# Rebalancing the pipelined step loop: query/key split remainder and routing counts onto the vector engine, second layernorm output a step later, an earlier score/turn/exp pair

A Trainium2 kernel in raw Bass, reviewed for correctness before it was run.

## The reference

~~~python
import numpy as np
import jax
import jax.numpy as jnp
def _softmax(x, axis=-1):
    return jax.nn.softmax(x, axis=axis)
def _gelu(x):
    return jax.nn.gelu(x, approximate=True)
def _silu(x):
    return jax.nn.silu(x)
def _sigmoid(x):
    return jax.nn.sigmoid(x)
def _layernorm(x, axis=-1, eps=1e-05):
    m = jnp.mean(x, axis=axis, keepdims=True)
    v = jnp.var(x, axis=axis, keepdims=True)
    return (x - m) / jnp.sqrt(v + eps)
def _scatter_add(tgt, idx, src, axis=0):
    return tgt.at[idx].add(src)
def _segment_sum(src, seg, n):
    return jax.ops.segment_sum(src, seg, n)
kernel_name = 'mk_lm_tower_d1_tok_ids512_r4_d8cc5d'
def setup_inputs(seed: int=0):
    np.random.seed(seed)
    _w = jnp.asarray
    def _rec_inputs():
        import jax
        import jax.numpy as jnp
        _rk = jax.random.key(seed)
        x = jax.random.randint(jax.random.fold_in(_rk, 1), (32, 256), 0, 125, jnp.int32)
        return x
    x = _rec_inputs()
    def _L0_tok_setup():
        import jax, jax.numpy as jnp
        import numpy as np
        VOCAB = 125
        DIM = 128
        CONTEXT = 2
        GROUPS = DIM // 4
        key = jax.random.key(seed)
        k1, k2, k3 = jax.random.split(key, 3)
        y = jax.random.randint(k1, (64, 512), 0, VOCAB, dtype=jnp.int64)
        emb_table = jax.random.normal(k2, (VOCAB, DIM), dtype=jnp.float32)
        conv_w = jax.random.normal(k3, (DIM, DIM // GROUPS, CONTEXT), dtype=jnp.float32) * 0.1
        return {'y': y, 'emb_table': emb_table, 'conv_w': conv_w}
    _L0_tok_all = _L0_tok_setup()
    _L0_tok_in = {k: v for k, v in _L0_tok_all.items() if k in ('emb_table', 'conv_w')}
    del _L0_tok_all
    def _L0_attn_setup():
        import jax, jax.numpy as jnp
        import numpy as np
        NUM_HEADS = 8
        WINDOW = 64
        key = jax.random.key(seed)
        k1, k2, k3, k4, k5 = jax.random.split(key, 5)
        B, T, D = (1, 1024, 128)
        x = jax.random.normal(k1, (B, T, D), dtype=jnp.float32)
        Wq = jax.random.normal(k2, (D, D), dtype=jnp.float32) * D ** (-0.5)
        Wk = jax.random.normal(k3, (D, D), dtype=jnp.float32) * D ** (-0.5)
        Wv = jax.random.normal(k4, (D, D), dtype=jnp.float32) * D ** (-0.5)
        rel_pos_bias = jax.random.normal(k5, (1, NUM_HEADS, 2 * WINDOW - 1), dtype=jnp.float32)
        return {'x': x, 'Wq': Wq, 'Wk': Wk, 'Wv': Wv, 'rel_pos_bias': rel_pos_bias}
    _L0_attn_all = _L0_attn_setup()
    _L0_attn_in = {k: v for k, v in _L0_attn_all.items() if k in ('Wq', 'Wk', 'Wv', 'rel_pos_bias')}
    del _L0_attn_all
    def _L0_ffn_setup():
        import jax, jax.numpy as jnp
        import numpy as np
        TOP_K = 2
        key = jax.random.key(seed)
        k1, k2, k3, k4 = jax.random.split(key, 4)
        B, S, D, F, E = (4, 128, 128, 512, 16)
        hidden_states = jax.random.normal(k1, (B, S, D), dtype=jnp.float32)
        gate_weight = jax.random.normal(k2, (E, D), dtype=jnp.float32) * 0.02
        w1 = jax.random.normal(k3, (E, F, D), dtype=jnp.float32) * 0.02
        w2 = jax.random.normal(k4, (E, D, F), dtype=jnp.float32) * 0.02
        return {'hidden_states': hidden_states, 'gate_weight': gate_weight, 'w1': w1, 'w2': w2}
    _L0_ffn_all = _L0_ffn_setup()
    _L0_ffn_in = {k: v for k, v in _L0_ffn_all.items() if k in ('gate_weight', 'w1', 'w2')}
    del _L0_ffn_all
    return {'x': x, 'L0_tok_emb_table': _L0_tok_in['emb_table'], 'L0_tok_conv_w': _L0_tok_in['conv_w'], 'L0_attn_Wq': _L0_attn_in['Wq'], 'L0_attn_Wk': _L0_attn_in['Wk'], 'L0_attn_Wv': _L0_attn_in['Wv'], 'L0_attn_rel_pos_bias': _L0_attn_in['rel_pos_bias'], 'L0_ffn_gate_weight': _L0_ffn_in['gate_weight'], 'L0_ffn_w1': _L0_ffn_in['w1'], 'L0_ffn_w2': _L0_ffn_in['w2']}
def reference(x, L0_tok_emb_table, L0_tok_conv_w, L0_attn_Wq, L0_attn_Wk, L0_attn_Wv, L0_attn_rel_pos_bias, L0_ffn_gate_weight, L0_ffn_w1, L0_ffn_w2):
    import jax
    import jax.numpy as jnp
    def _L0_tok_ref(y, emb_table, conv_w):
        import jax, jax.numpy as jnp
        import numpy as np
        VOCAB = 125
        DIM = 128
        CONTEXT = 2
        GROUPS = DIM // 4
        mask = y >= 0
        emb = emb_table[jnp.clip(y, 0)] * mask[..., None].astype(emb_table.dtype)
        x = jnp.transpose(emb, (0, 2, 1))
        x = jnp.pad(x, ((0, 0), (0, 0), (CONTEXT - 1, 0)))
        out = jax.lax.conv_general_dilated(x, conv_w, window_strides=(1,), padding='VALID', dimension_numbers=('NCH', 'OIH', 'NCH'), feature_group_count=GROUPS)
        out = jnp.transpose(out, (0, 2, 1))
        return jax.nn.relu(out)
    def _L0_attn_ref(x, Wq, Wk, Wv, rel_pos_bias):
        import jax, jax.numpy as jnp
        import numpy as np
        NUM_HEADS = 8
        WINDOW = 64
        B, T, D = x.shape
        H = NUM_HEADS
        hd = D // H
        scale = hd ** (-0.5)
        q = (x @ Wq.T).reshape(B, T, H, hd).transpose(0, 2, 1, 3)
        k = (x @ Wk.T).reshape(B, T, H, hd).transpose(0, 2, 1, 3)
        v = (x @ Wv.T).reshape(B, T, H, hd).transpose(0, 2, 1, 3)
        pos = jnp.arange(T)
        rel = jnp.clip(pos[:, None] - pos[None, :], -(WINDOW - 1), WINDOW - 1) + (WINDOW - 1)
        bias = rel_pos_bias[0][:, rel]
        scores = jnp.einsum('bhid,bhjd->bhij', q, k) * scale + bias[None]
        attn = jax.nn.softmax(scores, axis=-1)
        out = jnp.einsum('bhij,bhjd->bhid', attn, v)
        return out.transpose(0, 2, 1, 3).reshape(B, T, D)
    def _L0_ffn_ref(hidden_states, gate_weight, w1, w2):
        import jax, jax.numpy as jnp
        import numpy as np
        TOP_K = 2
        B, S, D = hidden_states.shape
        E = gate_weight.shape[0]
        x = hidden_states.reshape(-1, D)
        gate_logits = x @ gate_weight.T
        top_vals, top_idx = jax.lax.top_k(gate_logits, TOP_K)
        routing_w = jax.nn.softmax(top_vals, axis=-1)
        mask = jnp.any(top_idx[:, :, None] == jnp.arange(E)[None, None, :], axis=1)
        h = jax.nn.silu(jnp.einsum('td,efd->tef', x, w1))
        counts = jnp.sum(mask, axis=0)
        h_sum = jnp.einsum('tef,te->ef', h, mask.astype(h.dtype))
        h_mean = h_sum / jnp.maximum(counts, 1)[:, None].astype(h.dtype)
        y_mean = jnp.einsum('ef,edf->ed', h_mean, w2)
        y_mean = jnp.where((counts > 0)[:, None], y_mean, 0.0)
        out = jnp.einsum('tk,tkd->td', routing_w, y_mean[top_idx])
        return out.reshape(B, S, D)
    h = _L0_tok_ref(x, L0_tok_emb_table, L0_tok_conv_w)
    h = h + _L0_attn_ref(_layernorm(h, axis=-1), L0_attn_Wq, L0_attn_Wk, L0_attn_Wv, L0_attn_rel_pos_bias)
    h = h + _L0_ffn_ref(_layernorm(h, axis=-1), L0_ffn_gate_weight, L0_ffn_w1, L0_ffn_w2)
    return h
_drawn_inputs = setup_inputs
def setup_inputs(seed=0):
    import zlib
    import numpy as np
    out = dict(_drawn_inputs(seed))
    spreads = {}
    factors = {}
    for name, (base, spread) in spreads.items():
        noise = np.random.default_rng([zlib.crc32(name.encode()), seed]).standard_normal(out[name].shape)
        drawn = base * np.exp(spread * noise) if base else spread * noise
        out[name] = jnp.asarray(drawn.astype(out[name].dtype))
    for name, factor in factors.items():
        out[name] = (out[name] * factor).astype(out[name].dtype)
    return out
~~~

## The kernel before

This version passed the check below.

Parts that the change does not touch are left out, as marked.

~~~python
from contextlib import ExitStack
import concourse.bass as bass
from concourse import mybir
F32 = mybir.dt.float32
BF16 = mybir.dt.bfloat16
I32 = mybir.dt.int32
U32 = mybir.dt.uint32
ALU = mybir.AluOpType
ACT = mybir.ActivationFunctionType
AX = mybir.AxisListType
P = 128
BATCH, T, D = 32, 256, 128
NT = T // P
TILES = BATCH * NT
H, HD = 8, 16
VW = 32
VOCAB, CONTEXT, GROUP = 125, 2, 4
WINDOW = 64
NREL = 2 * WINDOW - 1
BIASW = NT * P + P
E, F = 16, 512
TOP_K = 2
CAP = BATCH * T + P
ZERO_ROW = E * CAP
BLOCKS = -(-(BATCH * T * TOP_K // P + E - 1) // 8) * 8
UNROLL = 8
AHEAD = 2
EPS = 1e-5
TURNS = BLOCKS // UNROLL
LOW = -3.0e38
TERMS = [(0, 0), (0, 1), (1, 0), (1, 1), (0, 2), (2, 0)]
KROWS = len(TERMS) * HD
POOL_CONSTANTS, DVE_CONSTANTS = 23, 16
FIRST_STEP, LAST_STEP = -5, BATCH + 2
# ... lines 35 to 52 left out
def tower_kernel(nc, x, emb, conv_w, wq, wk, wv, rel_bias, gate_w, w1, w2, out):
    with ExitStack() as ctx:
        def sb(name, shape, dt=F32):
            return ctx.enter_context(nc.sbuf_tensor(name, shape, dt))
        def pb(name, shape=(P, 512), dt=F32):
            return ctx.enter_context(nc.psum_tensor(name, list(shape), dt))
        def sem(name):
            return ctx.enter_context(nc.semaphore(name))
        expert_rows = nc.dram_tensor("expert_rows", (ZERO_ROW + P, D), F32)
        bias_rows = nc.dram_tensor("bias_rows", (H, 512), F32)
# ... lines 63 to 89 left out
        table = sb("table", [P, CONTEXT, D])
        bias_ext = sb("bias_ext", [H, 512])
        arena = sb("arena", [P, E * F])
        stack_cols = 2 * H * T // 2
        stack = [arena[0:KROWS, i * stack_cols:(i + 1) * stack_cols].bitcast(BF16).rearrange(
            "p (s h t) -> p s h t", s=2, h=H) for i in range(2)]
        bias_at, full_at = 2 * stack_cols, 2 * stack_cols + H * BIASW
        bias_flat = arena[:, bias_at:full_at]
        bias = bias_flat.rearrange("p (h u) -> p h u", h=H)
        qk_full = [arena[:, full_at + i * 2 * T:full_at + (i + 1) * 2 * T].rearrange(
            "p (s t) -> p s t", s=2) for i in range(2)]
        w2_nat = arena[:, :].rearrange("p (e f) -> p e f", e=E)
        w1_in = [sb(f"w1_in{i}", [P, 2, D]) for i in range(2)]
        w1T = sb("w1T", [P, E * F])
        tok = [sb(f"tok{i}", [P, T], I32) for i in range(2)]
        onehot = [sb(f"onehot{i}", [P, 1 + T]) for i in range(2)]
        hres = sb("hres", [P, TILES, D])
        stats = [sb(f"stats{i}", [P, NT, 6]) for i in range(2)]
        moments = [sb(f"moments{i}", [P, NT, 2]) for i in range(2)]
        var_eps = [sb(f"var_eps{i}", [P, NT]) for i in range(2)]
        rstd = [sb(f"rstd{i}", [P, NT]) for i in range(2)]
        xn = [sb(f"xn{i}", [P, NT, D]) for i in range(2)]
        xnT = [sb(f"xnT{i}", [P, T]) for i in range(2)]
        qk_rest = sb("qk_rest", [P, 2, T])
        qk_part = [sb(f"qk_part{i}", [P, 2, 3, T], BF16) for i in range(2)]
        v_op = [sb(f"v_op{i}", [P, NT, H, VW]) for i in range(4)]
        scored = sb("scored", [P, 2, H, NT * T])
        row_max = [sb(f"row_max{i}", [P, NT, H]) for i in range(2)]
        max_parts = [sb(f"max_parts{i}", [P, NT, 2 * H], BF16) for i in range(2)]
        maxT = [sb(f"maxT{i}", [P, T], BF16) for i in range(2)]
# ... lines 120 to 184 left out
        up_ps = ps_score + ps_turn
        turn_ps = [bank[:, 0:P] for bank in (bank_a, bank_b, bank_c, ps_val)]
        names = """plan_done padded block_turned result_done stored sums_zero gap_exp_done gate_mm gateT_done up_mm
        summed silu_done plan_dve plan_ready plan_mm count_mm gates_done blockT_done spread_mm y_done y_wide_done y_mm
        y_block_done mix_mm weights_in small_in bias_in bias_row bias_wide const_pool const_dve setup_pe setup_dve table_done
        bias_ps bias_done w2_in zero_row_out onehot_done embed_mm relu_done stat_dve rstd_pool xn_done xnT_mm xnT_done
        w1_mm w1_done qk_mm part1_done full_done split_pool part2_done v_mm v_done scores_mm scored_dve
        max_split max_mm maxT_done turned_mm exp_done val_mm oT_done o_mm o_chain o_norm_done hres_done
        ln2_dve rstd2_pool xn2_done xn2T_mm xn2T_done logit_mm route_dve gap_done chosen_kept count_pool rank_mm slot_dve""".split()
        S = {n: sem(n) for n in names}
        tok_in = [sem(f"tok_in{i}") for i in range(2)]
        w1_loaded = [sem(f"w1_loaded{i}") for i in range(2)]
        scattered = [sem(f"scattered{i}") for i in range(2)]
        block_in = [sem(f"block_in{i}") for i in range(UNROLL)]
        stacked = [sem(f"stacked{i}") for i in range(2)]
        STAT, SPLIT, LN2, RSTD2, ROUTE, COUNT, SLOT = 4, 2, 4, 2, 8, 2, 4
        SP, PE, DVE = mybir.EngineType.SP, mybir.EngineType.PE, mybir.EngineType.DVE
        def plan_values(engine, at, largest_value):
            values = []
            for half in range(UNROLL // 4):
                _, four = nc.values_load_multi_w_load_instructions(
                    plan_i[0:1, bass.ds(at + 4 * half, 4)], engines=[engine], min_val=0, max_val=largest_value,
# ... lines 207 to 209 left out
        def route_logits(v, b):
            if b.live:
                v.wait_ge(S["logit_mm"], b.n + 1)
                v.tensor_copy(logits[:, :, :].rearrange("p t e -> p (t e)"), logit_ps).then_inc(S["route_dve"], 1)
        def route_largest(v, b):
            if b.live:
                v.wait_ge(S["route_dve"], ROUTE * b.n + 1)
                for t in range(NT):
                    v.max(largest[:, t, :], logits[:, t, :]).then_inc(S["route_dve"], 1)
        def route_index(v, b):
            if b.live:
                v.wait_ge(S["route_dve"], ROUTE * b.n + 1 + NT)
                for t in range(NT):
                    v.max_index(largest_at[:, t, :], largest[:, t, :], logits[:, t, :]).then_inc(S["route_dve"], 1)
        def route_choice(v, b):
            if b.live:
                v.wait_ge(S["route_dve"], ROUTE * b.n + 1 + 2 * NT)
                wait(v, S["chosen_kept"], b.n - 1)
                wait(v, S["slot_dve"], SLOT * b.n - SLOT)
                for k in range(TOP_K):
                    at = largest_at[:, :, k:k + 1].broadcast_to([P, NT, E])
                    ex = expert_f[:, :].unsqueeze(1).broadcast_to([P, NT, E])
                    v.tensor_tensor(chosen[b.par][:, k, :, :], ex, at, ALU.is_equal).then_inc(S["route_dve"], 1)
                v.tensor_tensor(gap_all[:, bass.ds(NT * b.n, NT)].unsqueeze(2), largest[:, :, 1:2],
                                largest[:, :, 0:1], ALU.subtract).then_inc(S["gap_done"], 1)
        def route_mask(v, b):
            if b.live:
                v.wait_ge(S["route_dve"], ROUTE * b.n + 1 + 2 * NT + TOP_K)
                v.wait_ge(S["gap_done"], b.n + 1)
                wait(v, S["rank_mm"], b.n - 1)
                wait(v, S["count_pool"], COUNT * b.n - COUNT)
                v.tensor_tensor(mask[b.par][:, :, :], chosen[b.par][:, 0, :, :], chosen[b.par][:, 1, :, :],
                                ALU.add).then_inc(S["route_dve"], 1)
        def place(v, b, stage):
            if not b.live:
                return
            if stage == 0:
                v.wait_ge(S["rank_mm"], b.n + 1)
                wait(v, S["slot_dve"], SLOT * b.n)
                v.tensor_tensor(slot[:, :, :], rank_ps.rearrange("p (t e) -> p t e", e=E),
                                region[:, :].unsqueeze(1).broadcast_to([P, NT, E]), ALU.add).then_inc(
                    S["slot_dve"], 1)
            if stage == 1:
                v.wait_ge(S["slot_dve"], SLOT * b.n + 1)
                v.tensor_tensor(slot_of[:, :, :, :], chosen[b.par][:, :, :, :],
                                slot[:, :, :].unsqueeze(1).broadcast_to([P, TOP_K, NT, E]), ALU.mult).then_inc(
                    S["slot_dve"], 1)
            if stage == 2:
                v.wait_ge(S["slot_dve"], SLOT * b.n + 2)
                v.tensor_reduce(slot_f[:, :], slot_of[:, :, :, :].rearrange("p k t e -> p (k t) e"), AX.X,
                                ALU.add).then_inc(S["slot_dve"], 1)
            if stage == 3:
                v.wait_ge(S["slot_dve"], SLOT * b.n + 3)
                wait(v, scattered[b.par], 16 * TOP_K * NT * b.half)
                v.tensor_copy(slot_i[b.par][:, :], slot_f[:, :]).then_inc(S["slot_dve"], 1)
        def finish_sync(sp):
            for i in range(2):
                sp.wait_ge(scattered[i], 16 * TOP_K * TILES // 2)
            sp.wait_ge(S["plan_done"], 1)
            with sp.Fori(0, E) as e:
# ... lines 270 to 313 left out
        def finish_vector(v):
# ... lines 315 to 358 left out
            def add_hidden(turn):
                places = plan_values(DVE, 2 * P + UNROLL * turn, (E - 1) * F)
                for u, at in enumerate(places):
                    v.wait_ge(S["silu_done"], UNROLL * turn + u + 1)
                    wait(v, S["summed"], UNROLL * turn + u)
                    here = sums[:, bass.ds(at, F)]
                    v.tensor_tensor(here, here, hidden[u % 2], ALU.add).then_inc(S["summed"], 1)
            run_turns(v, add_hidden)
            v.wait_ge(S["w2_in"], 16)
            for e in range(E):
                v.wait_ge(S["spread_mm"], e + 1)
                wait(v, S["y_done"], e - 1)
                v.tensor_tensor_reduce(y_prod[e % 2], up_ps[e % 4][:, :], w2_nat[:, e, :], 1.0, 0.0, ALU.mult,
                                       ALU.add, yT[:, e:e + 1]).then_inc(S["y_done"], 1)
            v.wait_ge(S["y_done"], E)
            link(v.tensor_scalar(counts1[:, :], counts[:, :], 1.0, None, ALU.max))
            link(v.reciprocal(per_token[:, :], counts1[:, :]))
            v.tensor_tensor(y_wide[:, :, :], yT[:, :].unsqueeze(1).broadcast_to([P, 8, E]),
                            per_token[:, :].unsqueeze(1).broadcast_to([P, 8, E]), ALU.mult).then_inc(S["y_wide_done"], 1)
            v.wait_ge(S["y_mm"], 1)
            v.tensor_tensor(y_block[:, :, :], bank_c[:, 0:P].unsqueeze(1).broadcast_to([P, 8, D]),
                            tile_mask[:, :].unsqueeze(2).broadcast_to([P, 8, D]), ALU.mult).then_inc(
                S["y_block_done"], 1)
            for i in range(TILES // 4):
                v.wait_ge(S["mix_mm"], i + 1)
                here = hres[:, 4 * i:4 * i + 4, :].rearrange("p t d -> p (t d)")
                v.tensor_tensor(here, here, up_ps[i % 4][:, :], ALU.add).then_inc(S["result_done"], 1)
        def finish_tensor(pe):
            pe.wait_ge(S["count_pool"], COUNT * BATCH)
            pe.wait_ge(S["slot_dve"], SLOT * BATCH)
            pe.matmul(bank_c[:, 0:E], onesb[:, :], before[BATCH % 2][:, 0, :], start=True, stop=True).then_inc(
                S["count_mm"], 1)
            pe.wait_ge(S["plan_ready"], 1)
            for c in range(4):
                mm = pe.transpose(bank_c[0:1, c * P:(c + 1) * P], plan_f[:, c:c + 1], ident[:, :])
            mm.then_inc(S["plan_mm"], 1)
            pe.wait_ge(S["gates_done"], 1)
            pe.wait_ge(S["v_done"], BATCH)
            pe.wait_ge(S["w1_done"], BATCH)
            pe.wait_ge(S["o_norm_done"], BATCH)
            for g in range(8):
                mm = pe.transpose((bank_a, bank_b)[g // 4][:, (g % 4) * P:(g % 4 + 1) * P],
# ... lines 401 to 404 left out
            pe.wait_ge(S["gateT_done"], 2)
            pe.wait_ge(S["exp_done"], H * BATCH)
            def turn_rows(turn, u):
                pe.wait_ge(block_in[u], 16 * turn + 16)
# ... lines 409 to 440 left out
        def _(sp):
# ... lines 442 to 452 left out
            shifted = bass.AP(bias_rows, 0, [[1, P], [512, H], [1, BIASW]])
            sp.dma_start(probs[:, :, 0:BIASW], shifted).then_inc(S["bias_wide"], 16)
            def step(at):
                b = at(5)
                if b.live:
                    wait(sp, S["onehot_done"], b.n - 1)
                    row = x[bass.ds(b.n, 1), :]
                    sp.dma_start(tok[b.par][:, :], row.partition_broadcast(P)).then_inc(tok_in[b.par], 16)
                    wait(sp, S["w1_mm"], b.n - 1)
                    rows = w1.rearrange("e f d -> (e f) d")[bass.ds(b.n * 2 * P, 2 * P), :]
                    sp.dma_start(w1_in[b.par][:, :, :], rows.rearrange("(t p) d -> p t d", p=P)).then_inc(
                        w1_loaded[b.par], 16)
                b = at(3)
                if b.live:
                    sp.wait_ge(S["split_pool"], SPLIT * b.n + SPLIT)
                    sp.wait_ge(S["part2_done"], b.n + 1)
                    wait(sp, S["scores_mm"], H * b.n - H)
                    for i, (pq, pk) in enumerate(TERMS):
                        for side, part in ((0, pq), (1, pk)):
                            sp.dma_start(stack[b.par][i * HD:(i + 1) * HD, side, :, :],
                                         qk_part[b.par][:, side, part, :]).then_inc(stacked[b.par], 16)
            run_steps(sp, step)
            finish_sync(sp)
        @block.gpsimd
        def _(g):
# ... lines 478 to 524 left out
            def step(at):
                b = at(0)
                if b.live:
                    g.wait_ge(S["scored_dve"], NT * H * b.n + NT * H)
                    wait(g, S["max_mm"], b.n - 1)
                    m, parts = row_max[b.par], max_parts[b.par]
                    g.tensor_copy(parts[:, :, 0:H], m[:, :, :]).then_inc(S["max_split"], 1)
                    g.wait_ge(S["max_split"], 2 * b.n + 1)
                    g.tensor_tensor(parts[:, :, H:2 * H], m[:, :, :], parts[:, :, 0:H], ALU.subtract).then_inc(
                        S["max_split"], 1)
                b = at(-3)
                if b.live:
                    g.wait_ge(S["slot_dve"], SLOT * b.n + SLOT)
                    for k in range(TOP_K):
                        for t in range(NT):
                            c = k * NT + t
                            g.indirect_dma_start(expert_rows[0:ZERO_ROW, :],
                                                 bass.IndirectOffsetOnAxis(slot_i[b.par][:, c:c + 1], 0),
                                                 xn2[b.par][:, t, :], None).then_inc(scattered[b.par], 16)
                b = at(4)
                if b.live:
                    g.wait_ge(S["stat_dve"], STAT * b.n + STAT)
                    g.tensor_scalar(var_eps[b.par][:, :], moments[b.par][:, :, 1], EPS, None, ALU.add).then_inc(
                        S["rstd_pool"], 1)
                    g.wait_ge(S["rstd_pool"], 2 * b.n + 1)
                    g.tensor_tensor(rstd[b.par][:, :], var_eps[b.par][:, :], minus_half[:, :], ALU.pow).then_inc(
                        S["rstd_pool"], 1)
                b = at(3)
                if b.live:
                    full, part = qk_full[b.par], qk_part[b.par]
                    g.wait_ge(S["part1_done"], b.n + 1)
                    g.wait_ge(S["full_done"], b.n + 1)
                    wait(g, S["split_pool"], SPLIT * b.n)
                    g.tensor_tensor(qk_rest[:, :, :], full[:, :, :], part[:, :, 0, :], ALU.subtract).then_inc(
                        S["split_pool"], 1)
                    g.wait_ge(S["part2_done"], b.n + 1)
                    g.tensor_tensor(part[:, :, 2, :], qk_rest[:, :, :], part[:, :, 1, :], ALU.subtract).then_inc(
                        S["split_pool"], 1)
                b = at(-2)
                if b.live:
                    g.wait_ge(S["route_dve"], ROUTE * b.n + ROUTE)
                    keep = chosen_all[:, :, bass.ds(NT * b.n, NT), :]
                    g.tensor_copy(keep, chosen[b.par][:, :, :, :]).then_inc(S["chosen_kept"], 1)
                    wait(g, S["rank_mm"], b.n)
                    wait(g, S["count_pool"], COUNT * b.n)
                    cur, nxt, m = before[b.par], before[1 - b.par], mask[b.par]
                    g.tensor_tensor(cur[:, 1, :], cur[:, 0, :], m[:, 0, :], ALU.add).then_inc(S["count_pool"], 1)
                    g.wait_ge(S["count_pool"], COUNT * b.n + 1)
                    g.tensor_tensor(nxt[:, 0, :], cur[:, 1, :], m[:, 1, :], ALU.add).then_inc(S["count_pool"], 1)
                b = at(-1)
                if b.live:
                    g.wait_ge(S["ln2_dve"], LN2 * b.n + LN2)
                    g.tensor_scalar(var_eps2[:, :], moments2[:, :, 1], EPS, None, ALU.add).then_inc(S["rstd2_pool"], 1)
                    g.wait_ge(S["rstd2_pool"], RSTD2 * b.n + 1)
                    g.tensor_tensor(rstd2[:, :], var_eps2[:, :], minus_half[:, :], ALU.pow).then_inc(
                        S["rstd2_pool"], 1)
            run_steps(g, step)
            finish_gpsimd(g)
        @block.scalar
        def _(act):
            flat = bias_flat
            for i in range(1, 6, 2):
                act.wait_ge(S["bias_ps"], i + 1)
                bank = (bank_a, bank_b, bank_c)[i % 3]
                act.copy(flat[:, i * 512:(i + 1) * 512], bank[:, :]).then_inc(S["bias_done"], 1)
            def step(at):
                def exp(b, h):
                    if b.live:
                        act.wait_ge(S["turned_mm"], H * b.n + h + 1)
                        wait(act, S["val_mm"], 2 * b.n - 1 + h // 4)
                        act.activation(probs[:, h, :], ps_turn[h % 2][:, :], ACT.Exp).then_inc(S["exp_done"], 1)
                exp(at(-1), 6)
                b = at(4)
                if b.live:
                    act.wait_ge(S["embed_mm"], b.n + 1)
                    if at(3).live:
                        act.wait_ge(S["xnT_mm"], at(3).n + 1)
                    h = hres[:, bass.ds(NT * b.n, NT), :].rearrange("p t d -> p (t d)")
                    act.activation(h, emb_ps, ACT.Relu).then_inc(S["relu_done"], 1)
                b = at(3)
                if b.live:
                    act.wait_ge(S["xnT_mm"], b.n + 1)
                    wait(act, S["v_mm"], b.n - 1)
                    act.copy(xnT[b.par][:, :], xnT_ps).then_inc(S["xnT_done"], 1)
                b = at(0)
                if b.live:
                    act.wait_ge(S["max_mm"], b.n + 1)
                    wait(act, S["turned_mm"], H * b.n - H)
                    act.copy(maxT[b.par][0:2 * H, :], max_ps).then_inc(S["maxT_done"], 1)
                exp(at(-1), 7)
                b = at(3)
                if b.live:
                    act.wait_ge(S["qk_mm"], b.n + 1)
                    wait(act, stacked[b.par], 32 * len(TERMS) * b.half)
                    act.copy(qk_part[b.par][:, :, 0, :], qk_ps.rearrange("p (s t) -> p s t", s=2)).then_inc(
                        S["part1_done"], 1)
                exp(at(0), 0)
                exp(at(0), 1)
                b = at(-1)
                if b.live:
                    act.wait_ge(S["val_mm"], 2 * b.n + 2)
                    wait(act, S["o_mm"], b.n)
                    act.copy(oT[:, :], ps_val[:, :]).then_inc(S["oT_done"], 1)
                b = at(4)
                exp(at(0), 2)
                if b.live:
                    act.wait_ge(S["w1_mm"], b.n + 1)
                    act.copy(w1T[:, bass.ds(2 * P * b.n, 2 * P)], w1_ps).then_inc(S["w1_done"], 1)
                exp(at(0), 3)
                b = at(3)
                if b.live:
                    act.wait_ge(S["split_pool"], SPLIT * b.n + 1)
                    act.copy(qk_part[b.par][:, :, 1, :], qk_rest[:, :, :]).then_inc(S["part2_done"], 1)
                b = at(3)
                if b.live:
                    act.wait_ge(S["v_mm"], b.n + 1)
                    wait(act, S["val_mm"], 2 * b.n - 6)
                    act.copy(v_op[b.quarter][:, :, :, 0:HD],
                             v_ps.rearrange("p (t h d) -> p t h d", t=NT, d=HD)).then_inc(S["v_done"], 1)
                exp(at(0), 4)
                exp(at(0), 5)
# ... lines 646 to 648 left out
        def _(v):
# ... lines 650 to 655 left out
            for i in range(2):
                v.memset(maxT[i][:, :], 0.0).then_inc(S["const_dve"], 1)
                v.memset(onehot[i][:, 0:1], 0.0).then_inc(S["const_dve"], 1)
            v.memset(before[0][:, 0, :], 0.0).then_inc(S["const_dve"], 1)
            v.wait_ge(S["small_in"], 32)
            v.wait_ge(S["const_pool"], POOL_CONSTANTS)
            for k in range(CONTEXT):
                tap = conv_nat[:, :, k].unsqueeze(1).broadcast_to([P, P // GROUP, GROUP])
                v.tensor_tensor(conv_wide[:, k, :].rearrange("p (g c) -> p g c", c=GROUP),
                                group_mask[:, :].rearrange("p (g c) -> p g c", c=GROUP), tap, ALU.mult).then_inc(
                    S["setup_dve"], 1)
            v.wait_ge(S["setup_pe"], 1)
# ... lines 668 to 692 left out
            def step(at):
                def score(h, t):
                    b = at(1)
                    if b.live:
                        if t == 0:
                            v.wait_ge(S["scores_mm"], H * b.n + h + 1)
                            wait(v, S["turned_mm"], H * b.n - 2 * H + h + 1)
                            if h == 0:
                                wait(v, S["max_split"], 2 * b.n - 2)
                        u = P - P * t
                        v.tensor_tensor_reduce(scored[:, b.par, h, t * T:(t + 1) * T],
                                               ps_score[h % 2][:, t * T:(t + 1) * T], bias[:, h, u:u + T],
                                               1.0, LOW, ALU.add, ALU.max,
                                               row_max[b.par][:, t, h:h + 1]).then_inc(S["scored_dve"], 1)
                def tile_of(b, t):
                    return hres[:, bass.ds(NT * b.n + t, 1), :].rearrange("p t d -> p (t d)")
                score(0, 0)
# ... lines 710 to 712 left out
                if b.live:
                    v.wait_ge(tok_in[b.par], 16 * b.half + 16)
                    wait(v, S["embed_mm"], b.n - 1)
                    v.tensor_scalar(onehot[b.par][:, 1:1 + T], tok[b.par][:, :], float(VOCAB - 1), vocab_f[:, 0:1],
                                    ALU.min, ALU.is_equal).then_inc(S["onehot_done"], 1)
                place(v, at(-3), 1)
                score(1, 0)
                place(v, at(-3), 2)
                score(1, 1)
                place(v, at(-3), 3)
                score(2, 0)
                score(2, 1)
                b = at(3)
                if b.live:
                    v.wait_ge(S["part1_done"], b.n + 1)
                    wait(v, S["split_pool"], SPLIT * b.n - SPLIT)
                    v.tensor_copy(qk_full[b.par][:, :, :].rearrange("p s t -> p (s t)"), qk_ps).then_inc(
                        S["full_done"], 1)
                b = at(-2)
                if b.live:
                    v.wait_ge(S["xn2T_mm"], b.n + 1)
                    wait(v, S["logit_mm"], b.n)
                    v.tensor_copy(xn2T[:, :], xn2T_ps).then_inc(S["xn2T_done"], 1)
                score(3, 0)
                b = at(4)
                if b.live:
                    v.wait_ge(S["relu_done"], b.n + 1)
                    wait(v, S["xn_done"], NT * b.n - NT)
                    for t in range(NT):
                        v.bn_stats(stats[b.par][:, t, :], tile_of(b, t)).then_inc(S["stat_dve"], 1)
                score(3, 1)
                if b.live:
                    v.wait_ge(S["stat_dve"], STAT * b.n + NT)
                    for t in range(NT):
                        v.bn_aggr(moments[b.par][:, t, :], stats[b.par][:, t, :]).then_inc(S["stat_dve"], 1)
# ... lines 748 to 753 left out
                if b.live:
                    v.wait_ge(S["rstd_pool"], 2 * b.n + 2)
                    wait(v, S["xnT_mm"], b.n - 1)
                    for t in range(NT):
                        v.tensor_scalar(xn[b.par][:, t, :], tile_of(b, t), moments[b.par][:, t, 0:1],
                                        rstd[b.par][:, t:t + 1], ALU.subtract, ALU.mult).then_inc(S["xn_done"], 1)
                score(5, 1)
                route_choice(v, at(-2))
# ... lines 762 to 769 left out
                if b.live:
                    v.wait_ge(S["o_chain"], b.n + 1)
                    wait(v, S["hres_done"], b.n)
                    v.tensor_tensor(o_norm[:, :, :].rearrange("p t (h d) -> p (t h) d", d=HD), o[:, :, 0:HD],
                                    o_rec[:, :].unsqueeze(2).broadcast_to([P, NT * H, HD]), ALU.mult).then_inc(
                        S["o_norm_done"], 1)
                score(6, 1)
                if b.live:
                    v.wait_ge(S["o_norm_done"], b.n + 1)
                    h = hres[:, bass.ds(NT * b.n, NT), :]
                    v.tensor_tensor(h, h, o_norm[:, :, :], ALU.add).then_inc(S["hres_done"], 1)
                score(7, 0)
                if b.live:
                    v.wait_ge(S["hres_done"], b.n + 1)
                    wait(v, S["xn2_done"], NT * b.n)
                    for t in range(NT):
                        v.bn_stats(stats2[:, t, :], tile_of(b, t)).then_inc(S["ln2_dve"], 1)
                score(7, 1)
                if b.live:
                    v.wait_ge(S["ln2_dve"], LN2 * b.n + NT)
                    for t in range(NT):
                        v.bn_aggr(moments2[:, t, :], stats2[:, t, :]).then_inc(S["ln2_dve"], 1)
                    v.wait_ge(S["rstd2_pool"], RSTD2 * b.n + RSTD2)
                    wait(v, scattered[b.par], 16 * TOP_K * NT * b.half)
                    wait(v, S["xn2T_mm"], b.n - 1)
                    for t in range(NT):
                        v.tensor_scalar(xn2[b.par][:, t, :], tile_of(b, t), moments2[:, t, 0:1],
                                        rstd2[:, t:t + 1], ALU.subtract, ALU.mult).then_inc(S["xn2_done"], 1)
            run_steps(v, step)
            finish_vector(v)
        @block.tensor
        def _(pe):
            pe.wait_ge(S["const_pool"], POOL_CONSTANTS)
            pe.wait_ge(S["weights_in"], 80)
# ... lines 804 to 832 left out
            def step(at):
# ... lines 834 to 860 left out
                def values(b, group):
                    if not b.live:
                        return
                    pe.wait_ge(S["exp_done"], H * b.n + 4 * group + 4)
                    pe.wait_ge(S["v_done"], b.n + 1)
                    if group == 0:
                        wait(pe, S["oT_done"], b.n)
# ... lines 868 to 870 left out
                            mm = pe.matmul(ps_val[VW * q:VW * (q + 1), group * T:(group + 1) * T],
                                           v_op[b.quarter][:, j, h, :], probs[:, h, j * T:(j + 1) * T],
                                           start=(j == 0), stop=(j == NT - 1))
                    mm.then_inc(S["val_mm"], 1)
                score(0)
                turn(at(-1), 6)
                b = at(4)
                if b.live:
                    pe.wait_ge(S["onehot_done"], b.n + 1)
                    wait(pe, S["v_done"], b.n - 1)
                    wait(pe, S["w1_done"], b.n)
                    for t in range(NT):
                        for k in range(CONTEXT):
# ... lines 884 to 888 left out
                if b.live:
                    pe.wait_ge(S["xn_done"], NT * b.n + NT)
                    wait(pe, S["v_done"], b.n)
                    pe.wait_ge(S["w1_done"], b.n + 1)
                    for t in range(NT):
                        mm = pe.transpose(xnT_ps[:, t * P:(t + 1) * P], xn[b.par][:, t, :], ident[:, :])
                    mm.then_inc(S["xnT_mm"], 1)
                b = at(0)
                if b.live:
                    pe.wait_ge(S["max_split"], 2 * b.n + 2)
                    if at(-3).live:
                        wait(pe, S["slot_dve"], SLOT * at(-3).n + 1)
                    for t in range(NT):
                        mm = pe.transpose(max_ps[:, t * P:(t + 1) * P], max_parts[b.par][:, t, :], identb[:, :])
                    mm.then_inc(S["max_mm"], 1)
                score(1)
                turn(at(-1), 7)
                b = at(3)
                if b.live:
                    pe.wait_ge(S["xnT_done"], b.n + 1)
                    prev = at(-2)
                    if prev.live:
                        pe.wait_ge(S["o_norm_done"], prev.n + 1)
                    for side in range(2):
                        mm = pe.matmul(qk_ps[:, side * T:(side + 1) * T], wqkT[:, side, :], xnT[b.par][:, :],
                                       start=True, stop=True)
                    mm.then_inc(S["qk_mm"], 1)
                score(2)
                turn(at(0), 0)
                b = at(-2)
                if b.live:
                    pe.wait_ge(S["xn2_done"], NT * b.n + NT)
                    if at(0).live:
                        pe.wait_ge(S["maxT_done"], at(0).n + 1)
                    elif at(-3).live:
                        pe.wait_ge(S["slot_dve"], SLOT * at(-3).n + 1)
                    for t in range(NT):
                        mm = pe.transpose(xn2T_ps[:, t * P:(t + 1) * P], xn2[b.par][:, t, :], ident[:, :])
                    mm.then_inc(S["xn2T_mm"], 1)
                values(at(-1), 1)
                b = at(-2)
                if b.live:
                    pe.wait_ge(S["xn2T_done"], b.n + 1)
                    for t in range(NT):
                        mm = pe.matmul(logit_ps[:, t * E:(t + 1) * E], xn2T[:, t * P:(t + 1) * P], gateT[:, :],
                                       start=True, stop=True)
                    mm.then_inc(S["logit_mm"], 1)
                score(3)
                turn(at(0), 1)
                b = at(4)
                if b.live:
                    pe.wait_ge(w1_loaded[b.par], 16 * b.half + 16)
                    pe.wait_ge(S["relu_done"], b.n + 1)
                    prev = at(3)
                    if prev.live:
                        pe.wait_ge(S["xnT_done"], prev.n + 1)
                    for t in range(2):
                        mm = pe.transpose(w1_ps[:, t * P:(t + 1) * P], w1_in[b.par][:, t, :], ident[:, :])
                    mm.then_inc(S["w1_mm"], 1)
                score(4)
                turn(at(0), 2)
                b = at(-1)
                if b.live:
                    pe.wait_ge(S["oT_done"], b.n + 1)
                    other = at(3)
                    if other.live:
                        pe.wait_ge(S["part1_done"], other.n + 1)
                        pe.wait_ge(S["full_done"], other.n + 1)
                    for t in range(NT):
                        for group in range(2):
                            c = t * 2 + group
                            mm = pe.transpose(o_ps[:, c * P:(c + 1) * P],
                                              oT[:, group * T + t * P:group * T + (t + 1) * P], ident[:, :])
                    mm.then_inc(S["o_mm"], 1)
# ... lines 963 to 965 left out
                if b.live:
                    other = at(4)
                    if other.live:
                        pe.wait_ge(S["w1_done"], other.n + 1)
                    for t in range(NT):
                        mm = pe.matmul(v_ps[:, t * D:(t + 1) * D], xnT[b.par][:, t * P:(t + 1) * P], wvT[:, :],
                                       start=True, stop=True)
                    mm.then_inc(S["v_mm"], 1)
                score(6)
                turn(at(0), 4)
                b = at(-2)
                if b.live:
                    pe.wait_ge(S["route_dve"], ROUTE * b.n + ROUTE)
                    pe.wait_ge(S["count_pool"], COUNT * b.n + 1)
                    for t in range(NT):
                        pe.matmul(rank_ps[:, t * E:(t + 1) * E], earlier[:, :], mask[b.par][:, t, :],
                                  start=True, stop=False)
                        mm = pe.matmul(rank_ps[:, t * E:(t + 1) * E], onesb[:, :], before[b.par][:, t, :],
                                       start=False, stop=True)
                    mm.then_inc(S["rank_mm"], 1)
                score(7)
                turn(at(0), 5)
# ... lines 988 to 990 left out
_INS = ["x", "L0_tok_emb_table", "L0_tok_conv_w", "L0_attn_Wq", "L0_attn_Wk", "L0_attn_Wv", "L0_attn_rel_pos_bias",
        "L0_ffn_gate_weight", "L0_ffn_w1", "L0_ffn_w2"]
def kernel(**inputs):
# ... lines 994 to 999 left out
    for name in _INS:
        a = _np.ascontiguousarray(inputs[name])
        arrays[f"in_{name}"] = a
        args.append(nc.dram_tensor(f"in_{name}", a.shape, _mybir.dt.from_np(a.dtype), kind="ExternalInput").ap())
    out = nc.dram_tensor("out_0", (BATCH, T, D), _mybir.dt.float32, kind="ExternalOutput").ap()
# ... lines 1005 to 1008 left out
~~~

## The change

The step takes work off GpSimd. The vector engine forms the query/key remainder straight from PSUM into a double-buffered `qk_rest`, which removes the `qk_full` copy, and it also keeps the running expert counts through a new `route_count`. The second layernorm's scaling moves from the end of one step to early in the next, so the vector engine no longer waits for `rstd2` at a step's end. PE and ScalarE issue head 1's score and head 7's turn and exp earlier, to keep attention flowing.

~~~diff
--- before.py
+++ after.py
@@ -92,12 +92,12 @@
         arena = sb("arena", [P, E * F])
         stack_cols = 2 * H * T // 2
         stack = [arena[0:KROWS, i * stack_cols:(i + 1) * stack_cols].bitcast(BF16).rearrange(
             "p (s h t) -> p s h t", s=2, h=H) for i in range(2)]
-        bias_at, full_at = 2 * stack_cols, 2 * stack_cols + H * BIASW
-        bias_flat = arena[:, bias_at:full_at]
+        bias_at, rest_at = 2 * stack_cols, 2 * stack_cols + H * BIASW
+        bias_flat = arena[:, bias_at:rest_at]
         bias = bias_flat.rearrange("p (h u) -> p h u", h=H)
-        qk_full = [arena[:, full_at + i * 2 * T:full_at + (i + 1) * 2 * T].rearrange(
+        qk_rest = [arena[:, rest_at + i * 2 * T:rest_at + (i + 1) * 2 * T].rearrange(
             "p (s t) -> p s t", s=2) for i in range(2)]
         w2_nat = arena[:, :].rearrange("p (e f) -> p e f", e=E)
         w1_in = [sb(f"w1_in{i}", [P, 2, D]) for i in range(2)]
         w1T = sb("w1T", [P, E * F])
@@ -109,9 +109,8 @@
         var_eps = [sb(f"var_eps{i}", [P, NT]) for i in range(2)]
         rstd = [sb(f"rstd{i}", [P, NT]) for i in range(2)]
         xn = [sb(f"xn{i}", [P, NT, D]) for i in range(2)]
         xnT = [sb(f"xnT{i}", [P, T]) for i in range(2)]
-        qk_rest = sb("qk_rest", [P, 2, T])
         qk_part = [sb(f"qk_part{i}", [P, 2, 3, T], BF16) for i in range(2)]
         v_op = [sb(f"v_op{i}", [P, NT, H, VW]) for i in range(4)]
         scored = sb("scored", [P, 2, H, NT * T])
         row_max = [sb(f"row_max{i}", [P, NT, H]) for i in range(2)]
@@ -187,18 +186,18 @@
         names = """plan_done padded block_turned result_done stored sums_zero gap_exp_done gate_mm gateT_done up_mm
         summed silu_done plan_dve plan_ready plan_mm count_mm gates_done blockT_done spread_mm y_done y_wide_done y_mm
         y_block_done mix_mm weights_in small_in bias_in bias_row bias_wide const_pool const_dve setup_pe setup_dve table_done
         bias_ps bias_done w2_in zero_row_out onehot_done embed_mm relu_done stat_dve rstd_pool xn_done xnT_mm xnT_done
-        w1_mm w1_done qk_mm part1_done full_done split_pool part2_done v_mm v_done scores_mm scored_dve
+        w1_mm w1_done qk_mm part1_done rest_done split_pool part2_done v_mm v_done scores_mm scored_dve
         max_split max_mm maxT_done turned_mm exp_done val_mm oT_done o_mm o_chain o_norm_done hres_done
-        ln2_dve rstd2_pool xn2_done xn2T_mm xn2T_done logit_mm route_dve gap_done chosen_kept count_pool rank_mm slot_dve""".split()
+        ln2_dve rstd2_pool xn2_done xn2T_mm xn2T_done logit_mm route_dve gap_done chosen_kept count_dve rank_mm slot_dve""".split()
         S = {n: sem(n) for n in names}
         tok_in = [sem(f"tok_in{i}") for i in range(2)]
         w1_loaded = [sem(f"w1_loaded{i}") for i in range(2)]
         scattered = [sem(f"scattered{i}") for i in range(2)]
         block_in = [sem(f"block_in{i}") for i in range(UNROLL)]
         stacked = [sem(f"stacked{i}") for i in range(2)]
-        STAT, SPLIT, LN2, RSTD2, ROUTE, COUNT, SLOT = 4, 2, 4, 2, 8, 2, 4
+        STAT, LN2, RSTD2, ROUTE, COUNT, SLOT = 4, 4, 2, 8, 2, 4
         SP, PE, DVE = mybir.EngineType.SP, mybir.EngineType.PE, mybir.EngineType.DVE
         def plan_values(engine, at, largest_value):
             values = []
             for half in range(UNROLL // 4):
@@ -236,11 +235,22 @@
             if b.live:
                 v.wait_ge(S["route_dve"], ROUTE * b.n + 1 + 2 * NT + TOP_K)
                 v.wait_ge(S["gap_done"], b.n + 1)
                 wait(v, S["rank_mm"], b.n - 1)
-                wait(v, S["count_pool"], COUNT * b.n - COUNT)
+                wait(v, S["count_dve"], COUNT * b.n - COUNT)
                 v.tensor_tensor(mask[b.par][:, :, :], chosen[b.par][:, 0, :, :], chosen[b.par][:, 1, :, :],
                                 ALU.add).then_inc(S["route_dve"], 1)
+        def route_count(v, b, tile):
+            if b.live:
+                cur, nxt, m = before[b.par], before[1 - b.par], mask[b.par]
+                if tile == 0:
+                    v.wait_ge(S["route_dve"], ROUTE * b.n + ROUTE)
+                    wait(v, S["count_dve"], COUNT * b.n)
+                    v.tensor_tensor(cur[:, 1, :], cur[:, 0, :], m[:, 0, :], ALU.add).then_inc(S["count_dve"], 1)
+                else:
+                    v.wait_ge(S["count_dve"], COUNT * b.n + 1)
+                    wait(v, S["rank_mm"], b.n)
+                    v.tensor_tensor(nxt[:, 0, :], cur[:, 1, :], m[:, 1, :], ALU.add).then_inc(S["count_dve"], 1)
         def place(v, b, stage):
             if not b.live:
                 return
             if stage == 0:
@@ -383,9 +393,9 @@
                 v.wait_ge(S["mix_mm"], i + 1)
                 here = hres[:, 4 * i:4 * i + 4, :].rearrange("p t d -> p (t d)")
                 v.tensor_tensor(here, here, up_ps[i % 4][:, :], ALU.add).then_inc(S["result_done"], 1)
         def finish_tensor(pe):
-            pe.wait_ge(S["count_pool"], COUNT * BATCH)
+            pe.wait_ge(S["count_dve"], COUNT * BATCH)
             pe.wait_ge(S["slot_dve"], SLOT * BATCH)
             pe.matmul(bank_c[:, 0:E], onesb[:, :], before[BATCH % 2][:, 0, :], start=True, stop=True).then_inc(
                 S["count_mm"], 1)
             pe.wait_ge(S["plan_ready"], 1)
@@ -463,9 +473,9 @@
                     sp.dma_start(w1_in[b.par][:, :, :], rows.rearrange("(t p) d -> p t d", p=P)).then_inc(
                         w1_loaded[b.par], 16)
                 b = at(3)
                 if b.live:
-                    sp.wait_ge(S["split_pool"], SPLIT * b.n + SPLIT)
+                    sp.wait_ge(S["split_pool"], b.n + 1)
                     sp.wait_ge(S["part2_done"], b.n + 1)
                     wait(sp, S["scores_mm"], H * b.n - H)
                     for i, (pq, pk) in enumerate(TERMS):
                         for side, part in ((0, pq), (1, pk)):
@@ -550,28 +560,18 @@
                     g.tensor_tensor(rstd[b.par][:, :], var_eps[b.par][:, :], minus_half[:, :], ALU.pow).then_inc(
                         S["rstd_pool"], 1)
                 b = at(3)
                 if b.live:
-                    full, part = qk_full[b.par], qk_part[b.par]
-                    g.wait_ge(S["part1_done"], b.n + 1)
-                    g.wait_ge(S["full_done"], b.n + 1)
-                    wait(g, S["split_pool"], SPLIT * b.n)
-                    g.tensor_tensor(qk_rest[:, :, :], full[:, :, :], part[:, :, 0, :], ALU.subtract).then_inc(
-                        S["split_pool"], 1)
+                    g.wait_ge(S["rest_done"], b.n + 1)
                     g.wait_ge(S["part2_done"], b.n + 1)
-                    g.tensor_tensor(part[:, :, 2, :], qk_rest[:, :, :], part[:, :, 1, :], ALU.subtract).then_inc(
-                        S["split_pool"], 1)
+                    part = qk_part[b.par]
+                    g.tensor_tensor(part[:, :, 2, :], qk_rest[b.par][:, :, :], part[:, :, 1, :],
+                                    ALU.subtract).then_inc(S["split_pool"], 1)
                 b = at(-2)
                 if b.live:
                     g.wait_ge(S["route_dve"], ROUTE * b.n + ROUTE)
                     keep = chosen_all[:, :, bass.ds(NT * b.n, NT), :]
                     g.tensor_copy(keep, chosen[b.par][:, :, :, :]).then_inc(S["chosen_kept"], 1)
-                    wait(g, S["rank_mm"], b.n)
-                    wait(g, S["count_pool"], COUNT * b.n)
-                    cur, nxt, m = before[b.par], before[1 - b.par], mask[b.par]
-                    g.tensor_tensor(cur[:, 1, :], cur[:, 0, :], m[:, 0, :], ALU.add).then_inc(S["count_pool"], 1)
-                    g.wait_ge(S["count_pool"], COUNT * b.n + 1)
-                    g.tensor_tensor(nxt[:, 0, :], cur[:, 1, :], m[:, 1, :], ALU.add).then_inc(S["count_pool"], 1)
                 b = at(-1)
                 if b.live:
                     g.wait_ge(S["ln2_dve"], LN2 * b.n + LN2)
                     g.tensor_scalar(var_eps2[:, :], moments2[:, :, 1], EPS, None, ALU.add).then_inc(S["rstd2_pool"], 1)
@@ -593,8 +593,9 @@
                         act.wait_ge(S["turned_mm"], H * b.n + h + 1)
                         wait(act, S["val_mm"], 2 * b.n - 1 + h // 4)
                         act.activation(probs[:, h, :], ps_turn[h % 2][:, :], ACT.Exp).then_inc(S["exp_done"], 1)
                 exp(at(-1), 6)
+                exp(at(-1), 7)
                 b = at(4)
                 if b.live:
                     act.wait_ge(S["embed_mm"], b.n + 1)
                     if at(3).live:
@@ -610,9 +611,8 @@
                 if b.live:
                     act.wait_ge(S["max_mm"], b.n + 1)
                     wait(act, S["turned_mm"], H * b.n - H)
                     act.copy(maxT[b.par][0:2 * H, :], max_ps).then_inc(S["maxT_done"], 1)
-                exp(at(-1), 7)
                 b = at(3)
                 if b.live:
                     act.wait_ge(S["qk_mm"], b.n + 1)
                     wait(act, stacked[b.par], 32 * len(TERMS) * b.half)
@@ -632,10 +632,10 @@
                     act.copy(w1T[:, bass.ds(2 * P * b.n, 2 * P)], w1_ps).then_inc(S["w1_done"], 1)
                 exp(at(0), 3)
                 b = at(3)
                 if b.live:
-                    act.wait_ge(S["split_pool"], SPLIT * b.n + 1)
-                    act.copy(qk_part[b.par][:, :, 1, :], qk_rest[:, :, :]).then_inc(S["part2_done"], 1)
+                    act.wait_ge(S["rest_done"], b.n + 1)
+                    act.copy(qk_part[b.par][:, :, 1, :], qk_rest[b.par][:, :, :]).then_inc(S["part2_done"], 1)
                 b = at(3)
                 if b.live:
                     act.wait_ge(S["v_mm"], b.n + 1)
                     wait(act, S["val_mm"], 2 * b.n - 6)
@@ -715,8 +715,17 @@
                     wait(v, S["embed_mm"], b.n - 1)
                     v.tensor_scalar(onehot[b.par][:, 1:1 + T], tok[b.par][:, :], float(VOCAB - 1), vocab_f[:, 0:1],
                                     ALU.min, ALU.is_equal).then_inc(S["onehot_done"], 1)
                 place(v, at(-3), 1)
+                b = at(-2)
+                if b.live:
+                    wait(v, S["xn2_done"], NT * b.n)
+                    v.wait_ge(S["rstd2_pool"], RSTD2 * b.n + RSTD2)
+                    wait(v, scattered[b.par], 16 * TOP_K * NT * b.half)
+                    wait(v, S["xn2T_mm"], b.n - 1)
+                    for t in range(NT):
+                        v.tensor_scalar(xn2[b.par][:, t, :], tile_of(b, t), moments2[:, t, 0:1],
+                                        rstd2[:, t:t + 1], ALU.subtract, ALU.mult).then_inc(S["xn2_done"], 1)
                 score(1, 0)
                 place(v, at(-3), 2)
                 score(1, 1)
                 place(v, at(-3), 3)
@@ -724,11 +733,11 @@
                 score(2, 1)
                 b = at(3)
                 if b.live:
                     v.wait_ge(S["part1_done"], b.n + 1)
-                    wait(v, S["split_pool"], SPLIT * b.n - SPLIT)
-                    v.tensor_copy(qk_full[b.par][:, :, :].rearrange("p s t -> p (s t)"), qk_ps).then_inc(
-                        S["full_done"], 1)
+                    wait(v, S["split_pool"], b.n - 1)
+                    v.tensor_tensor(qk_rest[b.par][:, :, :], qk_ps.rearrange("p (s t) -> p s t", s=2),
+                                    qk_part[b.par][:, :, 0, :], ALU.subtract).then_inc(S["rest_done"], 1)
                 b = at(-2)
                 if b.live:
                     v.wait_ge(S["xn2T_mm"], b.n + 1)
                     wait(v, S["logit_mm"], b.n)
@@ -772,13 +781,15 @@
                     wait(v, S["hres_done"], b.n)
                     v.tensor_tensor(o_norm[:, :, :].rearrange("p t (h d) -> p (t h) d", d=HD), o[:, :, 0:HD],
                                     o_rec[:, :].unsqueeze(2).broadcast_to([P, NT * H, HD]), ALU.mult).then_inc(
                         S["o_norm_done"], 1)
+                route_count(v, at(-2), 0)
                 score(6, 1)
                 if b.live:
                     v.wait_ge(S["o_norm_done"], b.n + 1)
                     h = hres[:, bass.ds(NT * b.n, NT), :]
                     v.tensor_tensor(h, h, o_norm[:, :, :], ALU.add).then_inc(S["hres_done"], 1)
+                route_count(v, at(-2), 1)
                 score(7, 0)
                 if b.live:
                     v.wait_ge(S["hres_done"], b.n + 1)
                     wait(v, S["xn2_done"], NT * b.n)
@@ -788,14 +799,8 @@
                 if b.live:
                     v.wait_ge(S["ln2_dve"], LN2 * b.n + NT)
                     for t in range(NT):
                         v.bn_aggr(moments2[:, t, :], stats2[:, t, :]).then_inc(S["ln2_dve"], 1)
-                    v.wait_ge(S["rstd2_pool"], RSTD2 * b.n + RSTD2)
-                    wait(v, scattered[b.par], 16 * TOP_K * NT * b.half)
-                    wait(v, S["xn2T_mm"], b.n - 1)
-                    for t in range(NT):
-                        v.tensor_scalar(xn2[b.par][:, t, :], tile_of(b, t), moments2[:, t, 0:1],
-                                        rstd2[:, t:t + 1], ALU.subtract, ALU.mult).then_inc(S["xn2_done"], 1)
             run_steps(v, step)
             finish_vector(v)
         @block.tensor
         def _(pe):
@@ -873,8 +878,10 @@
                                            start=(j == 0), stop=(j == NT - 1))
                     mm.then_inc(S["val_mm"], 1)
                 score(0)
                 turn(at(-1), 6)
+                score(1)
+                turn(at(-1), 7)
                 b = at(4)
                 if b.live:
                     pe.wait_ge(S["onehot_done"], b.n + 1)
                     wait(pe, S["v_done"], b.n - 1)
@@ -900,10 +907,8 @@
                         wait(pe, S["slot_dve"], SLOT * at(-3).n + 1)
                     for t in range(NT):
                         mm = pe.transpose(max_ps[:, t * P:(t + 1) * P], max_parts[b.par][:, t, :], identb[:, :])
                     mm.then_inc(S["max_mm"], 1)
-                score(1)
-                turn(at(-1), 7)
                 b = at(3)
                 if b.live:
                     pe.wait_ge(S["xnT_done"], b.n + 1)
                     prev = at(-2)
@@ -952,9 +957,9 @@
                     pe.wait_ge(S["oT_done"], b.n + 1)
                     other = at(3)
                     if other.live:
                         pe.wait_ge(S["part1_done"], other.n + 1)
-                        pe.wait_ge(S["full_done"], other.n + 1)
+                        pe.wait_ge(S["rest_done"], other.n + 1)
                     for t in range(NT):
                         for group in range(2):
                             c = t * 2 + group
                             mm = pe.transpose(o_ps[:, c * P:(c + 1) * P],
@@ -975,9 +980,9 @@
                 turn(at(0), 4)
                 b = at(-2)
                 if b.live:
                     pe.wait_ge(S["route_dve"], ROUTE * b.n + ROUTE)
-                    pe.wait_ge(S["count_pool"], COUNT * b.n + 1)
+                    pe.wait_ge(S["count_dve"], COUNT * b.n + 1)
                     for t in range(NT):
                         pe.matmul(rank_ps[:, t * E:(t + 1) * E], earlier[:, :], mask[b.par][:, t, :],
                                   start=True, stop=False)
                         mm = pe.matmul(rank_ps[:, t * E:(t + 1) * E], onesb[:, :], before[b.par][:, t, :],
~~~

## The check

The check is the build for the chip, then a run in the instruction-level simulator with its race detector on. The run must end, and the outputs must be finite and agree with the reference within bounds. The ways it can end:

A. it passes
B. a data race: two accesses to the same memory (SBUF, PSUM or DRAM) that nothing orders, a PSUM bank conflict among them
C. a semaphore race: a wait that different increments can meet, or an increment or clear that is not ordered with a wait and can change what the wait sees
D. deadlock or hang: instructions wait on each other for ever, whether the build finds the cycle, the simulator stops, or the run times out
E. NaN or inf turns up in an output or on the way
F. wrong values: finite, but they differ from the reference by more than the check allows
G. a read of memory that was never written or still holds another tile's data, or an access out of bounds
H. the build refuses the kernel: no space, an operand or instruction that the hardware rules do not allow, or a check of the builder such as low-precision accumulation
I. the chip stops the program with an error

## The review, before the run

In a step s, `at(k)` is read as block s+k. The omitted definitions are assumed to match their visible callers.

**qk_rest (arena, two buffers).** DVE writes it, and ACT and GpSimd read it.
- RAW: both readers wait `rest_done` at `b.n + 1`.
- WAR: DVE waits `split_pool` at `b.n - 1`, so GpSimd has finished block n-2. GpSimd waited `part2_done` for that block first, so the one wait also covers the ACT reader.
- Space: 4096 + 3072 + 2·512 = 8192 columns, exactly E·F.
- The later `w2_nat` load reuses these bytes. Every block's stack DMAs wait for `split_pool` and `part2_done`, and the block's scores follow those DMAs, so any load ordered after the last scores is safe.

**split_pool.** It now rises once per block. SP waits `b.n + 1` and DVE `b.n - 1`; both match. No visible use of `SPLIT`, `full_done` or `count_pool` remains.

**qk_part.** DVE now reads part 0. ACT overwrites it two blocks later, after `stacked` reaches 192 per earlier same-parity block (12 DMAs of 16). Those DMAs wait for `split_pool`, which follows `rest_done`, so the read is ordered. Part 2 is written after `part2_done`, itself behind the same `stacked` wait.

**qk_ps bank.** DVE reads after `part1_done`, so ACT and DVE do not overlap. PE's `o_ps` transposes wait `rest_done`, and the next qk matmul waits `o_norm_done`. The subtract has one PSUM operand, and both inputs and the output are [P, 2, T].

**before / mask counts.**
- Tile 0 drops the old `rank_mm >= n` wait. It writes `cur[:, 1, :]`, last read by PE in rank n-2. `route_mask` waits `rank_mm` at `b.n - 1` earlier in the same DVE stream, which suffices.
- Tile 1 writes `nxt[:, 0, :]`, read by rank n-1, and waits `rank_mm` at `b.n`.
- DVE's own RAW pairs wait `count_dve` at 2n and 2n+1.
- Rank n needs 2n+1, given by tile 0 before DVE reaches `score(7, 0)`. PE issues rank before `score(7)`, so there is no cycle.
- The final wait of 64 equals 2·32.
- The initial memset of `before[0]` is on DVE. By step 2, chains through PE and GpSimd have returned to DVE; the omitted setup waits are not visible.

**xn2 one step later.**
- `moments2`, `stats2` and `rstd2` are single buffers. Block n's xn2 runs early in step n+2. Block n+1's `bn_stats` is at the end of that step and waits `xn2_done` at 2(n+1).
- GpSimd rewrites `rstd2` only after that block's `ln2_dve`.
- `rstd2_pool` for block n comes from GpSimd's previous step, none of whose waits needs the new DVE step.
- `xn2[b.par]` waits for block n-2's scatter, issued in step n+1, and for its transpose. Block n's own scatter is issued only in step n+3, so it cannot satisfy that count early.
- PE's xn2T comes after `score(2)` and `turn(at(0), 0)`. DVE places xn2 ahead of `score(1, 0)`, so neither blocks the other.
- Block 31 is handled at step 33; the last step is 34.

**Moved score(1), turn 7, exp 7.** PE runs turn 7 before the embed matmuls, and ACT runs exp 7 before the relu, so the orders agree. The pair needs head 7's scores from an earlier step, exp 5 from the previous step, and `val_mm` of 2(s-1), also from the previous step. `score(1)` needs the previous head 7 consumed, also a step earlier. These banks are separate from those used by embed, xnT and max.

**Numerics.** The remainder is still float32 qk minus its bf16 rounding. Count additions are unchanged.

**Python scope.** The inserted `b = at(-2)` is replaced by `b = at(3)` before the next outer use. `route_count` does not disturb the outer `at(-1)` block.

The least trusted place is `route_count` tile 0, whose ordering rests on `route_mask` preceding it in omitted lines. `ROUTE` = 8 and PE's need for the mask support that.

Chances: A 0.87, B 0.04, C 0.01, D 0.03, E 0.005, F 0.015, G 0.01, H 0.015, I 0.005.

Forecast: A

## The result

The version passed the check.

## Why

No earlier failing try or run with a part left out is shown, only this pass and the pass before it. The slips below are therefore reasoned and not run.

**Second layernorm.** `xn2` of block n is now written in step n+2, while `moments2`, `stats2` and `rstd2` stay single.
- The write waits `v.wait_ge(S["rstd2_pool"], RSTD2 * b.n + RSTD2)`. GpSimd reaches 2n+2 only after `ln2_dve` is 4n+4, so both `moments2` and `rstd2` belong to block n.
- The next block's `bn_stats`, later in the same DVE step, waits `wait(v, S["xn2_done"], NT * b.n)`, which is 2(n+1) for that block. GpSimd writes the next `rstd2` only after that block's `ln2_dve`.
- The placement matters. On PE, the `xn2T_ps` transposes wait for `xn2_done` and come before `score(3)`. On DVE, `xn2` comes before `score(1, 0)`. Placed after DVE's `xn2T` copy, which precedes `score(3, 0)`, DVE would wait at that copy for `xn2T_mm`, and PE would wait at the transposes for `xn2`: a hang.

**Counts.** `before` is now updated by DVE, as `mask` already was.
- Tile 0 no longer waits for `rank_mm` at n. `route_mask` waits n-1, enough for the buffer rank n-2 read.
- In the same step, `place` for block n-1 has already waited `S["rank_mm"], b.n + 1`, which equals n. Its stage 1 needs `SLOT * b.n + 1`, which only stage 0 gives.
- Tile 0 waits `ROUTE * b.n + ROUTE`, and 1 + 2 + 2 + 2 + 1 gives the eight increments, the last from `route_mask`. A later `route_mask` on the same engine would have hung, and the run ended.
- Each block raises `count_dve` twice. PE asks 2n+1, and `finish_tensor` asks 64 after 32 blocks.

**Query/key remainder.** `qk_rest` has two buffers, and DVE waits `wait(v, S["split_pool"], b.n - 1)`, so block n-2 has been read. GpSimd waited `part2_done` first, so ACT's read is covered too. With one buffer, that wait would no longer cover block n-1's readers.

`split_pool` now rises once per block and SP waits `b.n + 1`. Had the old 2n+2 stayed, SP would wait at block 1 for a count of 4, which block 3's split supplies. Block 3's `part1_done` copy on ACT waits `stacked[1]` at 192, from the block 1 transfers SP had not issued: a hang.

The columns end at 4096 + 3072 + 1024 = 8192, exactly `E * F`.

**Shared qk bank.** DVE reads `qk_ps` after `part1_done`. PE's `o_ps` transposes wait `rest_done`. The subtract has one PSUM input, within the limit given by the Trainium skill ("PSUM — Partial Sum Buffer").

**Moved pair.** PE runs turn 7 before embed, and ACT runs exp 7 before relu, so neither waits for work behind the other. Exp 7 of block s-1 in step s needs `val_mm` at 2(s-1), reached in PE's previous step. Moving it on PE alone would have changed the relative order of the two engines.

**Numerics.** The remainder is still the float32 product minus its bf16 rounding.

The pass does not show whether the change is faster. The bodies of `score` and `turn` on PE, the setup waits and the `w2_nat` load lie in omitted lines; that they hold rests on the run.

## On a chip

The simulator pass gives no chip timing for the moved work. The Trainium skill ("VectorE: DVE Perf Modes" and "SBUF — State Buffer") says that a VectorE instruction can read stale what the one before it on that engine wrote when no semaphore stands between them, which the `count_dve` waits supply, and that a VectorE instruction with two SBUF inputs contends with a GpSimd instruction that reads SBUF. The new `route_count` additions are of that kind, so the gain on a chip is unknown (not run).

## The review in hindsight

The forecast was right. The deciding steps were the lifetime check on the single `moments2` and `rstd2` under "xn2 one step later", and the comparison of PE's and DVE's order there. The `split_pool` recount closed the other likely hang.

One closure was weaker than the code allowed. The review called `route_count` tile 0 the least trusted place because its ordering "rests on `route_mask` preceding it in omitted lines". Two visible lines help. `place(v, at(-3), 1)` runs earlier in the same step and waits for stage 0, which had waited `rank_mm` at exactly the value whose wait was dropped. And the wait for `ROUTE * b.n + ROUTE`, which the review cited only as support through `ROUTE` = 8, cannot be met unless `route_mask` was issued earlier on that engine, so a wrong order would hang and not race.

## What to carry to other kernels

When a consumer moves into a later step, redo the lifetime of every buffer it reads or writes, the single-buffered ones first, and check that the next writer waits, itself or through a chain, for the consumer to finish. Then place the moved instruction against the in-order stream of each engine that depends on it, to see that no earlier wait needs something behind it. When the number of increments per block changes, recompute every wait on that semaphore. When a wait is dropped and the access still needs a bound, name the wait or explicit drain already passed on that engine that gives it.
